# A change to a kernel

A Trainium2 kernel in raw Bass for eight cores. Each change is traced through the code before it is run; then its result is given, and at the end why.

## The inputs

From the reference program:

~~~python
kernel_name = 'mk_conv_seq_d1_conv_nchw256_8d740e'
_drawn_inputs = setup_inputs
def setup_inputs(seed: int = 0):
    np.random.seed(seed)
    _w = jnp.asarray
    def _rec_inputs():
        import jax
        import jax.numpy as jnp
        _gk = jax.random.key(seed)
        x = -0.0002091 + 1 * jax.random.normal(jax.random.fold_in(_gk, 1), (32, 256, 56, 56), jnp.float32)
        return x
    x = _rec_inputs()
    def _L0_conv_setup():
        import jax, jax.numpy as jnp
        import numpy as np
        B, C, H, W = (32, 256, 56, 56)
        WS = 7
        NH = 4
        DH = 64
        CMID = 256
        EPS = 1e-05
        def _depthwise(x, w):
            return jax.lax.conv_general_dilated(x, w, window_strides=(1, 1), padding='SAME', feature_group_count=x.shape[1], dimension_numbers=('NCHW', 'OIHW', 'NCHW'))
        key = jax.random.key(seed)
        ks = jax.random.split(key, 12)
        return {'x': jax.random.normal(ks[0], (B, C, H, W), jnp.float32), 'bn_gamma': jnp.ones((C,), jnp.float32), 'bn_beta': jnp.zeros((C,), jnp.float32), 'bn_mean': jnp.zeros((C,), jnp.float32), 'bn_var': jnp.ones((C,), jnp.float32), 'w_qk': jax.random.normal(ks[1], (2 * C, C), jnp.float32) * 0.05, 'w_v': jax.random.normal(ks[2], (CMID, C), jnp.float32) * 0.05, 'w_conv3': jax.random.normal(ks[3], (CMID, 1, 3, 3), jnp.float32) * 0.1, 'w_conv5': jax.random.normal(ks[4], (CMID, 1, 5, 5), jnp.float32) * 0.1, 'w_conv7': jax.random.normal(ks[5], (CMID, 1, 7, 7), jnp.float32) * 0.1, 'attn_w': jax.random.uniform(ks[6], (1, CMID, 1, 1), jnp.float32), 'c3_w': jax.random.uniform(ks[7], (1, CMID, 1, 1), jnp.float32), 'c5_w': jax.random.uniform(ks[8], (1, CMID, 1, 1), jnp.float32), 'c7_w': jax.random.uniform(ks[9], (1, CMID, 1, 1), jnp.float32), 'w_proj': jax.random.normal(ks[10], (C, CMID), jnp.float32) * 0.05}
    _L0_conv_all = _L0_conv_setup()
    _L0_conv_in = {k: v for k, v in _L0_conv_all.items() if k in ('bn_gamma', 'bn_beta', 'bn_mean', 'bn_var', 'w_qk', 'w_v', 'w_conv3', 'w_conv5', 'w_conv7', 'attn_w', 'c3_w', 'c5_w', 'c7_w', 'w_proj', )}
    del _L0_conv_all
    return {
        "x": x,
        "L0_conv_bn_gamma": _L0_conv_in["bn_gamma"],
        "L0_conv_bn_beta": _L0_conv_in["bn_beta"],
        "L0_conv_bn_mean": _L0_conv_in["bn_mean"],
        "L0_conv_bn_var": _L0_conv_in["bn_var"],
        "L0_conv_w_qk": _L0_conv_in["w_qk"],
        "L0_conv_w_v": _L0_conv_in["w_v"],
        "L0_conv_w_conv3": _L0_conv_in["w_conv3"],
        "L0_conv_w_conv5": _L0_conv_in["w_conv5"],
        "L0_conv_w_conv7": _L0_conv_in["w_conv7"],
        "L0_conv_attn_w": _L0_conv_in["attn_w"],
        "L0_conv_c3_w": _L0_conv_in["c3_w"],
        "L0_conv_c5_w": _L0_conv_in["c5_w"],
        "L0_conv_c7_w": _L0_conv_in["c7_w"],
        "L0_conv_w_proj": _L0_conv_in["w_proj"],
    }
def setup_inputs(seed=0):
    import zlib
    import numpy as np
    out = dict(_drawn_inputs(seed))
    spreads = {'L0_conv_bn_gamma': (1.0, 0.2),
     'L0_conv_bn_beta': (0.0, 0.1),
     'L0_conv_bn_mean': (0.0, 0.1),
     'L0_conv_bn_var': (1.0, 0.2)}
    factors = {}
    for name, (base, spread) in spreads.items():
        noise = np.random.default_rng([zlib.crc32(name.encode()), seed]).standard_normal(out[name].shape)
        drawn = base * np.exp(spread * noise) if base else spread * noise
        out[name] = jnp.asarray(drawn.astype(out[name].dtype))
    for name, factor in factors.items():
        out[name] = (out[name] * factor).astype(out[name].dtype)
    return out
~~~

## The kernel

This version passes the check below. Parts that the changes do not touch are left out, as marked.

~~~python
from contextlib import ExitStack
import concourse.bass as bass
from concourse import mybir
ALU = mybir.AluOpType
ACT = mybir.ActivationFunctionType
F32 = mybir.dt.float32
F16 = mybir.dt.float16
AX_X = mybir.AxisListType.X
NCORES = 8
P = 128
WS = 7
T = WS * WS
DH = 64
EPS = 1e-5
def window_attention_block(nc, x, w_qk_t, w_v_t, w_proj_t, bn, taps_in, out):
    B, C, HW = x.shape
    H = W = 56
    N1, N2 = H // WS, W // WS
    KC = C // P
    ROW = N2 * T
    PAD = ROW + DH - T
    PAIRS = N2 // 2
    CP = P
    T2 = 2 * T
    BANK = 512
    WB = BANK // P
    NW = N1 * N2
    CB = BANK // NW
    CSTEPS = CP // (2 * CB)
    YW = 4
    SCALE = float(DH) ** -0.5
    G2 = 13
    UP = 64.0
    UP_OUT = 8.0
    PASSES = ((0, 0), (0, 1), (1, 0))
    NP = len(PASSES)
    QUARTERS = ((0, 0), (1, 1), (0, 1), (1, 0))
    TAP_GROUPS = -(-T // WB)
    WARM_UP = 28
    ctx = ExitStack()
    with ctx:
        def sb(name, shape, dt=F32):
            return ctx.enter_context(nc.sbuf_tensor(name, shape, dt))
        def sem(name):
            return ctx.enter_context(nc.semaphore(name))
        ps = ctx.enter_context(nc.psum_tensor("ps", [P, 8, BANK], F32))
        QKB, VB, SB, OB = 0, 2, 4, 6
        QK_ORDER = (2, 3, 0, 1)
        CONVB, CONVB_LAST = (QKB, SB, QKB, SB, OB, QKB, OB, SB), (QKB, SB, VB, QKB, SB, VB, OB, SB)
        CTB = (OB, QKB)
        def conv_banks(i):
            return CONVB if i + 1 < B else CONVB_LAST
        xb = sb("xb", [P, 2, KC, HW])
        xf = sb("xf", [P, 2, KC, ROW])
        xn = sb("xn", [P, 2, 2, KC, N2, DH], F16)
        q = sb("q", [P, 2, KC, PAD], F16)
        k = sb("k", [P, 2, KC, ROW], F16)
        kd_flat = sb("kd", [P, 2 * KC * 2 * ROW], F16)
        vc = sb("vc", [P, NW * CP])
        O = sb("O", [P, 2, N1, ROW])
        taps = sb("taps", [P, 2 * CP * T2 + P - T2], F16)
        Pn = sb("Pn", [P, PAIRS, KC, 2, T])
        ph = sb("ph", [P, 2, 2, PAIRS // 2, KC, 2, DH], F16)
        pt = sb("pt", [P, 2, 2 * PAIRS * KC // 2, P], F16)
        xc_flat = sb("xc", [P, 2 * 2 * 2 * ROW], F16)
        mx = sb("mx", [P, 2, N2])
        sm = sb("sm", [P, 2, N2])
        rs = sb("rs", [P, 2, N2])
        wqk = sb("wqk", [P, 2, KC, 2 * C], F16)
        wv = sb("wv", [P, 2, KC, 2, CP], F16)
        wp = sb("wp", [P, 2, 2, C], F16)
        ident = sb("ident", [P, P])
        zero = sb("zero", [P, 1])
        bnp = sb("bnp", [P, 4, KC])
        bna = sb("bna", [P, 5, KC])
        consts = sb("consts", [P, 2, KC])
# ... lines 77 to 80 left out
        kd_rows = kd_flat[:].rearrange("p (e u o t) -> p e u o t", u=2, o=KC, e=2)
        xc = xc_flat[:].rearrange("p (u r e t) -> p u r e t", u=2, r=2, e=2)
        NS, NF = WS * G2 * WS, 2 * C
# ... lines 84 to 87 left out
        def staged(n, parts=P):
            used[0] += n
            return stage[0:parts, used[0] - n:used[0]]
        NQ, NV = KC * 2 * C, KC * 2 * CP
        w_in = staged(NQ + NV + 2 * C)
        NK = KC * (T + 25 + 9 + 3) + 2
# ... lines 94 to 128 left out
        x_second = sem("x_second_rows_loaded")
        x_loaded = sem("x_loaded")
        stored = sem("stored")
        xf_ready = sem("xf_ready")
        xn_hi = sem("xn_hi")
        xn_lo = sem("xn_lo")
        qk_done = sem("qk_done")
        qk_hi = sem("qk_hi")
        qk_lo = sem("qk_lo")
        k_spread = sem("k_spread")
        v_done = sem("v_done")
        v_hi = sem("v_hi")
        v_lo = sem("v_lo")
        s_done = sem("s_done")
        max_ready = sem("max_ready")
        s_read = sem("s_read")
        exp_ready = sem("exp_ready")
        sum_ready = sem("sum_ready")
        rec_ready = sem("rec_ready")
# ... lines 148 to 161 left out
        proj_done = sem("proj_done")
        res_done = sem("res_done")
        R1, R2, R4 = N1, 2 * N1, 4 * N1
        C2 = 2 * CSTEPS
        XC_POOL = 5
        XC_VECTOR = N1 - XC_POOL
        def xc_pool(i):
            return XC_POOL if i + 1 < B else 0
        x_v = x.rearrange("b (k p) n -> b p k n", p=P)
        out_v = out.rearrange("b (k p) n -> b p k n", p=P)
        def rows_of(t, lo, hi, a=slice(0, WS)):
            return t.rearrange("p (a i w) -> p a i w", a=WS, i=N1)[:, a, lo:hi]
        EARLY, LATE = 2 * KC, KC
        def pixels(t, r):
            v = t.rearrange("p (a i b j) -> p i j a b", a=WS, i=N1, b=WS, j=N2)
            return v[:, r]
        def tokens(t):
            return t.rearrange("p (j t) -> p j t", t=T)
        Pw = Pn[:, :, :, :, 0:T].rearrange("p (b r) o e k -> p b (r o e) k", b=2)
        S = ps[:, SB:SB + 2, 0:ROW].rearrange("p b (g k) -> p b g k", k=T)
        vq = vc[:].bitcast(F16).rearrange("p (u x c y) -> p u x c y", u=2, x=NW // YW, y=YW)
        conv = vc[0:T2].rearrange("p (h x c y) -> p h x c y", h=2, x=NW // YW, y=YW // 2)
        tap_cols = taps[:, 0:2 * CP * T2].rearrange("p (u c k) -> p u c k", u=2, c=CP)
        taps_f32 = taps[:].bitcast(F32)
        TAP_WORDS = (2 * CP * T2 + P - T2) // 2
        DVE_CLEARS, ACT_CLEARS = TAP_WORDS // 8, 2 * (TAP_WORDS // 8)
        CLEAR = TAP_WORDS // 16
        def qk_parts(u, g):
            src = ps[:, (QKB, QKB + 1, VB, VB + 1)[g], 0:ROW]
            h = QK_ORDER[g]
            return (q[:, u, h, 0:ROW] if h < KC else k[:, u, h - KC]), src
        def wqk_half(half, u):
            n = slice((1 - half) * C, (2 - half) * C)
            return wqk[:, u, :, n], w_in[:, 0:NQ].rearrange("p (k n) -> p k n", k=KC)[:, :, n]
        def window(n):
            return divmod(n, YW)
        def v_parts(u, r, b):
            x0 = (r % N1 * N2 + b * WB) // YW
            bank = (VB if r == N1 else QKB) + b
            return [(vq[:, u, x0 + x],
                     ps[:, bank, x * YW * CP:(x + 1) * YW * CP].rearrange("p (y c) -> p c y", y=YW))
                    for x in range(WB // YW)]
        def v_head(u, n, ob):
            x, y = window(n)
            return vq[:, u, x, ob * DH:(ob + 1) * DH, y]
        def p_split(u, b):
            return ph[:, b, u, :, :, :, 0:T].rearrange("p r o e k -> p (r o e) k")
        def conv_part(i, s, b):
            cps = slice((2 * s + b) * CB, (2 * s + b + 1) * CB)
            return conv[:, :, :, cps], ps[0:T2, conv_banks(i)[s] + b].rearrange("p (n h x y) -> p h x n y", n=CB, h=2, y=YW // 2)
        def tap_part(g, u, e):
            n = min(WB, T - g * WB)
            return (tap_cols[DH * e:DH * e + T, u, :, T * e + g * WB:T * e + g * WB + n],
                    ps[DH * e:DH * e + T, SB + u, 0:n * P].rearrange("p (k c) -> p c k", k=n))
        TAPS_BY_ROW = (0, 0, 2, 4, 6, 8, 10, 12, TAP_GROUPS)
        SCORES_BY_ROW = (0, 8, 12)
        SHIFT_ROWS, SUM_ROWS = (2, 3), (5, 6)
        CONV_BEFORE, CONV_BEFORE_LAST = 2, 3
        LOAD_ROWS, STORE_ROWS = range(2, 2 + EARLY), range(2 + EARLY, 2 + EARLY + KC)
        HALF = N1 // 2
        STORES = 2 * KC
        TAPS_IN_ROW = [range(*TAPS_BY_ROW[r:r + 2]) for r in range(N1)]
        block = ctx.enter_context(nc.Block())
        @block.sync
        def _(sp):
            def load(n, kc, lo, hi, a=slice(0, WS)):
                sp.dma_start(rows_of(xb[:, n % 2, kc], lo, hi, a),
                             rows_of(x_v[n][:, kc], lo, hi, a)).then_inc(x_loaded, 16)
            def store(n, kc, lo, hi):
                sp.dma_start(rows_of(out_v[n][:, kc], lo, hi), rows_of(xb[:, n % 2, kc], lo, hi)).then_inc(stored, 16)
            sp.dma_start(bnp[:], bn).then_inc(bn_loaded, 16)
            for kc in range(KC):
                sp.dma_start(rows_of(xb[:, 0, kc], 0, 1), rows_of(x_v[0][:, kc], 0, 1)).then_inc(x_first, 16)
            sp.dma_start(w_in[:, 0:NQ], w_qk_t).then_inc(wqk_loaded, 16)
            sp.dma_start(k_in, taps_in).then_inc(loads, 16)
            sp.dma_start(w_in[:, NQ:NQ + NV], w_v_t).then_inc(wv_loaded, 16)
            for kc in range(KC):
                sp.dma_start(rows_of(xb[:, 0, kc], 1, 4), rows_of(x_v[0][:, kc], 1, 4)).then_inc(x_second, 16)
            def spread_k(i, r):
                sp.wait_ge(qk_lo, i * R4 + 4 * r + KC)
                for e in range(2):
                    p = slice(DH * e, DH * (e + 1))
                    sp.dma_start(kd_rows[p, e], k[p]).then_inc(k_spread, 16)
            def turn_p(i, r):
                for b in range(2):
                    sp.wait_ge(p_lo, i * R2 + 2 * r + b + 1)
                    if r or i:
                        sp.wait_ge(pv_done, i * R1 + r)
                    sp.dma_start_transpose(pt[:, b], ph[:, b].rearrange("p u r o e k -> p (u r o e k)")).then_inc(
                        p_turned, 16)
            spread_k(0, 0)
            sp.dma_start(w_in[:, NQ + NV:], w_proj_t).then_inc(wp_loaded, 16)
            for kc in range(KC):
                sp.dma_start(rows_of(xb[:, 0, kc], 4, N1), rows_of(x_v[0][:, kc], 4, N1)).then_inc(x_loaded, 16)
            for i in range(B):
                for r in range(1, N1 + 1):
                    if i + 1 < B and r in LOAD_ROWS:
                        sp.wait_ge(s_done, i * R2 + 2 * r)
                        if i and r == LOAD_ROWS[0]:
                            sp.wait_ge(stored, (i * STORES - KC) * 16)
                        kc, part = divmod(r - LOAD_ROWS[0], 2)
                        load(i + 1, kc, 0, HALF, (slice(0, WS // 2), slice(WS // 2, WS))[part])
                    elif i and r in STORE_ROWS:
                        sp.wait_ge(s_done, i * R2 + 2 * r)
                        store(i - 1, r - STORE_ROWS[0], HALF, N1)
                    if r < N1 or i + 1 < B:
                        spread_k(i, r)
                    if i == 0 or r > 1:
                        turn_p(i, r - 1)
                if i + 1 < B:
                    if i:
                        sp.wait_ge(stored, i * STORES * 16)
                    for kc in range(KC):
                        load(i + 1, kc, HALF, N1)
                    sp.wait_ge(res_done, (i + 1) * R2 + 2 * HALF)
                    for kc in range(KC):
                        store(i, kc, 0, HALF)
                    turn_p(i, N1)
            last, cuts = B - 1, (0, 5, N1)
            for lo, hi in zip(cuts, cuts[1:]):
                for kc in range(KC):
                    sp.wait_ge(res_done, B * R2 + 2 * (hi - 1) + kc + 1)
                    sp.dma_start(rows_of(out_v[last][:, kc], lo, hi),
                                 rows_of(xb[:, last % 2, kc], lo, hi)).then_inc(stored, 16)
            sp.wait_ge(stored, (last * STORES + KC * (len(cuts) - 1)) * 16)
        @block.gpsimd
        def _(pool):
# ... lines 289 to 295 left out
            nc.gpsimd.memset(xn[:].rearrange("p u b k j t -> p (u b k j) t")[:, :, T:], 0.0).then_inc(pads_zero, 1)
            nc.gpsimd.memset(q[:].rearrange("p u o t -> p (u o) t")[:, :, ROW:], 0.0).then_inc(pads_zero, 1)
            nc.gpsimd.memset(kd_flat[:].bitcast(F32), 0.0).then_inc(pads_zero, 1)
            nc.gpsimd.memset(ph[:].rearrange("p b u r o e k -> p (b u r o e) k")[:, :, T:], 0.0).then_inc(pads_zero, 1)
            R = WS // 2
# ... lines 301 to 307 left out
            def merge_taps():
                steps = [3]
                pool.wait_ge(loads, 16)
                def then(ins):
                    steps[0] += 1
                    ins.then_inc(pool_chain, 1)
                    pool.wait_ge(pool_chain, steps[0])
                def weight(w, n):
                    flat = w.rearrange("p o a b -> p o (a b)")
                    then(nc.gpsimd.tensor_tensor(flat, flat, cw[:, n].unsqueeze(2).broadcast_to(list(flat.shape)),
                                                 ALU.mult))
# ... lines 319 to 325 left out
                one = w7[:, :, WS // 2, WS // 2]
                nc.gpsimd.tensor_tensor(one, one, ones[:].broadcast_to([P, KC]), ALU.add).then_inc(weff_ready, 1)
            def clear_taps(lo, hi):
                for at in range(lo, hi, CLEAR):
                    m = nc.gpsimd.memset(taps_f32[:, at:min(at + CLEAR, hi)], 0.0)
                m.then_inc(taps_zero, 1)
# ... lines 332 to 336 left out
            def split_xn(i, r):
                if r >= 2:
                    pool.wait_ge(v_done, i * R2 + 2 * (r - 1))
                    pool.wait_ge(qk_done, i * R4 + 4 * (r - 1))
                pool.wait_ge(xf_ready, KC * (i * R1 + r + 1))
                whole = xf[:, r % 2].rearrange("p k (j t) -> p k j t", t=T)
                high, low = (xn[:, u, r % 2, :, :, 0:T] for u in range(2))
                nc.gpsimd.tensor_tensor(high, whole, ones[:].unsqueeze(2).unsqueeze(3).broadcast_to([P, KC, N2, T]),
                                        ALU.mult).then_inc(xn_hi, 1)
                pool.wait_ge(xn_hi, i * R1 + r)
                nc.gpsimd.tensor_tensor(low, whole, high, ALU.subtract).then_inc(xn_lo, 1)
            def normalise_p(i, r):
                for b in range(2):
                    pool.wait_ge(rec_ready, i * R2 + 2 * r + b + 1)
                    nc.gpsimd.tensor_tensor(Pw[:, b], Pw[:, b], rs[:, b].unsqueeze(2).broadcast_to([P, N2, T]),
                                            ALU.mult).then_inc(p_ready, 1)
            def p_low(i, r):
                for b in range(2):
                    pool.wait_ge(p_hi, i * R2 + 2 * r + b + 1)
                    nc.gpsimd.tensor_tensor(p_split(1, b), Pw[:, b], p_split(0, b), ALU.subtract).then_inc(p_lo, 1)
            def xc_low(i, r):
                for b in range(2 if r < xc_pool(i) else 1):
                    t = slice(b * WB * T, (b + 1) * WB * T)
                    pool.wait_ge(xc_hi, i * R2 + 2 * r + b + 1)
                    nc.gpsimd.tensor_tensor(xc[:, 1, r % 2, :, t], O[:, :, r, t], xc[:, 0, r % 2, :, t],
                                            ALU.subtract).then_inc(xc_lo, 1)
# ... lines 363 to 380 left out
        def _(pe):
            def transpose_weff():
                pe.wait_ge(weff_ready, 1)
                for ob in range(KC):
                    m = nc.tensor.transpose(ps[0:T, SB, ob * P:(ob + 1) * P],
                                            w7[:, ob].rearrange("p a b -> p (a b)"), ident[:])
                m.then_inc(weff_t_done, 1)
            def build_taps(r, g):
# ... lines 389 to 394 left out
                for k in range(g * WB, min(g * WB + WB, T)):
                    a, b = k // WS, k % WS
                    for u in range(2):
                        for e in range(2):
                            to = ps[DH * e:DH * e + T, SB + u, (k % WB) * P:(k % WB + 1) * P]
                            m = nc.tensor.matmul(to.rearrange("p (o d) -> p o d", d=DH),
                                                 shift[:, b, WS - 1 - a:2 * WS - 1 - a].rearrange("p a b -> p (a b)"),
                                                 weff[:, u, :, e], start=True, stop=True)
                m.then_inc(taps_done, 1)
            def project_qk(i, r, groups):
                pe.wait_ge(xn_lo, i * R1 + r + 1)
                for g in groups:
                    if r and g < 2:
                        pe.wait_ge(v_lo, i * R2 + 2 * (r - 1) + g + 1)
                    elif r == 1:
                        pe.wait_ge(res_done, (i + 1) * R2)
                    if r and g >= 2:
                        pe.wait_ge(qk_lo, i * R4 + 4 * (r - 1) + g + 1)
                    h = QK_ORDER[g]
                    for n, (u, v) in enumerate(PASSES):
                        for kc in range(KC):
                            m = nc.tensor.matmul(tokens(qk_parts(0, g)[1]), wqk[:, u, kc, h * P:(h + 1) * P],
                                                 xn[:, v, r % 2, kc, :, 0:T], start=(n == 0 and kc == 0),
                                                 stop=(n == NP - 1 and kc == KC - 1))
                    m.then_inc(qk_done, 1)
            def project_v(i, r, b):
                pe.wait_ge(xn_lo, i * R1 + r + 1)
                pe.wait_ge(qk_lo, i * R4 + 4 * r + b + 1 + (KC if r == N1 else 0))
                bank = (VB if r == N1 else QKB) + b
                for j in range(b * WB, (b + 1) * WB):
                    for n, (u, v) in enumerate(PASSES):
                        for kc in range(KC):
                            for e in range(2):
                                m = nc.tensor.matmul(ps[DH * e:DH * (e + 1), bank, j % WB * CP:(j % WB + 1) * CP],
                                                     xn[:, u, r % 2, kc, j], wv[:, v, kc, e],
                                                     start=(n == 0 and kc == 0), stop=(n == NP - 1 and kc == KC - 1))
                m.then_inc(v_done, 1)
            def scores_start(i, r):
                pe.wait_ge(qk_lo, i * R4 + 4 * (r + 1))
                pe.wait_ge(k_spread, (i * R1 + r + 1) * 2 * 16)
                if i == 0 and r == 0:
                    pe.wait_ge(weff_lo, 1)
                if i == 0 and r < N1:
                    pe.wait_ge(taps_hi, TAPS_BY_ROW[r + 1])
                    pe.wait_ge(taps_lo, TAPS_BY_ROW[r + 1])
            def scores(i, r, g):
                p, ob, w = g // 4, g // 2 % 2, g % 2
                t = (2 * p + w) * T
                b, s = p // 2, (p % 2 * KC + ob) * T2
                if r and g % N2 == 0:
                    pe.wait_ge(s_read, i * R2 + 2 * (r - 1) + b + 1)
                for n, (u, v) in enumerate(PASSES):
                    m = nc.tensor.matmul(tokens(ps[DH * w:DH * (w + 1), SB + b, s:s + T2]), q[:, u, ob, t:t + DH],
                                         kd[:, v, ob, :, 2 * p + w], start=(n == 0), stop=(n == NP - 1))
                if g % N2 == N2 - 1:
                    m.then_inc(s_done, 1)
            def all_scores(i, r):
                scores_start(i, r)
                for g in range(2 * N2):
                    scores(i, r, g)
            def attend(i, r):
                pe.wait_ge(p_turned, (i * R1 + r + 1) * 2 * 16)
                pe.wait_ge(v_lo, i * R2 + 2 * (r + 1))
                if r:
                    pe.wait_ge(o_read, i * R2 + 2 * r)
                for j in range(N2):
                    for n, (u, v) in enumerate(PASSES):
                        for e, ob in QUARTERS:
                            rows = slice(DH * e, DH * (e + 1))
                            g, at = j // 2 % 2 * KC + ob, j % 2 * DH
                            m = nc.tensor.matmul(ps[DH * ob:DH * (ob + 1), OB + e, j * T:(j + 1) * T],
                                                 v_head(u, r * N2 + j, ob)[rows],
# ... lines 467 to 469 left out
            def convolve_bank(i, s, b):
# ... lines 471 to 479 left out
                elif first in (QKB, VB) and i + 1 < B:
                    pe.wait_ge(qk_lo, (i + 1) * R4 + 4 * (first == VB) + 2 * (first == QKB))
                elif first == OB:
                    pe.wait_ge(o_read, (i + 1) * R2)
# ... lines 484 to 491 left out
            def convolve(i, steps):
                for s in steps:
                    for b in range(2):
                        convolve_bank(i, s, b)
            def transpose_conv(i, r):
                if r == 0:
                    pe.wait_ge(conv_read, (i + 1) * CSTEPS)
                    pe.wait_ge(conv_read_b, (i + 1) * CSTEPS)
                for j in range(N2):
                    if r >= 2 and j % WB == 0:
                        pe.wait_ge(xcs_ready, i * R2 + 2 * (r - 2) + j // WB + 1)
                    x, y = window(r * N2 + j)
                    m = nc.tensor.transpose(ps[:, CTB[r % 2] + j // WB, j % WB * T2:(j % WB + 1) * T2],
                                            conv[:, y // 2, x, :, y % 2], ident[0:T2, 0:T2])
                    if j % WB == WB - 1:
                        m.then_inc(ct_done, 1)
            def project_out(i, r):
# ... lines 509 to 514 left out
                for ob in range(KC):
                    if r:
                        pe.wait_ge(res_done, (i + 1) * R2 + 2 * (r - 1) + ob + 1)
                    elif i + 1 < B:
                        pe.wait_ge(v_lo, (i + 1) * R2 + ob + 1)
                    for n, (u, v) in enumerate(PASSES):
                        for e in range(2):
# ... lines 522 to 579 left out
        def _(act):
# ... lines 581 to 587 left out
            def normalise(i, r, halves=range(KC)):
                image = i + r // N1
                if image == 0 and r == 0:
                    act.wait_ge(x_first, 16 * KC)
                elif image == 0 and r == 1:
                    act.wait_ge(x_second, 16 * KC)
                elif image == 0 and r == 4:
                    act.wait_ge(x_loaded, 16 * KC)
                elif r == N1:
                    act.wait_ge(x_loaded, (image * (EARLY + LATE)) * 16)
                elif image and r == HALF:
                    act.wait_ge(x_loaded, (KC + image * (EARLY + LATE)) * 16)
                if r >= 2:
                    act.wait_ge(xn_lo, i * R1 + r - 1)
                for kc in halves:
                    nc.scalar.activation(
                        xf[:, r % 2, kc].rearrange("p (j a b) -> p j a b", a=WS, b=WS),
                        pixels(xb[:, image % 2, kc], r % N1), ACT.Identity,
                        bias=bna[:, 3, kc:kc + 1], scale=bna[:, 2, kc:kc + 1]).then_inc(xf_ready, 1)
            def qk_high(i, r, groups):
                if r and 0 in groups:
                    act.wait_ge(s_done, i * R2 + 2 * r)
                for g in groups:
                    act.wait_ge(qk_done, i * R4 + 4 * r + g + 1)
                    nc.scalar.mul(*qk_parts(0, g), 1.0 / UP).then_inc(qk_hi, 1)
            def v_high(i, r, banks=range(2)):
                for b in banks:
                    if r == N1 and b == 0:
                        act.wait_ge(ct_done, i * R2 + 2)
                    act.wait_ge(v_done, i * R2 + 2 * r + b + 1)
                    for dst, src in v_parts(0, r, b):
                        m = nc.scalar.mul(dst, src, 1.0 / UP)
                    m.then_inc(v_hi, 1)
            def exponentials(i, r, halves=range(2)):
                for b in halves:
                    act.wait_ge(s_read, i * R2 + 2 * r + b + 1)
                    nc.scalar.activation(Pw[:, b], Pw[:, b], ACT.Exp, scale=SCALE).then_inc(exp_ready, 1)
            def p_high(i, r):
                for b in range(2):
                    act.wait_ge(p_ready, i * R2 + 2 * r + b + 1)
                    if r or i:
                        act.wait_ge(p_turned, (i * R1 + r) * 2 * 16)
                    nc.scalar.copy(p_split(0, b), Pw[:, b]).then_inc(p_hi, 1)
            def read_o(i, r):
                act.wait_ge(pv_done, i * R1 + r + 1)
                for e in range(2):
                    nc.scalar.mul(O[:, e, r], ps[:, OB + e, 0:ROW], aw[:, e:e + 1]).then_inc(o_read, 1)
            def read_conv(i, s):
                if s == 0:
                    act.wait_ge(pv_done, (i + 1) * R1)
                act.wait_ge(conv_done, i * C2 + 2 * s + 1)
                nc.scalar.mul(*conv_part(i, s, 0), 1.0 / (UP * UP_OUT)).then_inc(conv_read, 1)
            def xc_high(i, r):
                if r >= 2:
                    act.wait_ge(proj_done, i * R2 + 2 * (r - 1))
                for b in range(2):
                    act.wait_ge(xcs_ready, i * R2 + 2 * r + b + 1)
                    t = slice(b * WB * T, (b + 1) * WB * T)
                    nc.scalar.copy(xc[:, 0, r % 2, :, t], O[:, :, r, t]).then_inc(xc_hi, 1)
            def read_taps(g):
                act.wait_ge(taps_done, g + 1)
                for e in range(2):
                    m = nc.scalar.copy(*tap_part(g, 0, e))
                m.then_inc(taps_hi, 1)
            normalise(0, 0)
            act.wait_ge(wqk_loaded, 16)
            for half in range(2):
                nc.scalar.mul(*wqk_half(half, 0), UP).then_inc(wqk_hi, 1)
            act.wait_ge(wv_loaded, 16)
            nc.scalar.mul(wv[:, 0].rearrange("p k e n -> p (k e n)"), w_in[:, NQ:NQ + NV], UP).then_inc(weights_hi, 1)
            act.wait_ge(shift_drawn, 1)
            nc.scalar.copy(shift, shift_f32).then_inc(shift_ready, 1)
# ... lines 660 to 663 left out
            act.wait_ge(weff_t_done, 1)
            nc.scalar.mul(weff_flat[:, 0], ps[0:T, SB, 0:C], UP).then_inc(weff_hi, 1)
            act.wait_ge(loads, 16)
            nc.scalar.mul(aw[:], aw_in, 1.0 / UP_OUT).then_inc(aw_ready, 1)
            v_high(0, 0)
            normalise(0, 2)
            for i in range(B):
                ahead = i + 1 < B
                for r in range(1, N1 + 1):
                    taps_here = TAPS_IN_ROW[r] if i == 0 and r < N1 else ()
                    if i == 0 or r > 1:
                        exponentials(i, r - 1)
                    if r < N1 or ahead:
                        qk_high(i, r, (0, 1))
                    if i == 0 and r == 1:
                        act.wait_ge(taps_zero, 4)
                    if r < N1 and (ahead or r + 2 < N1):
                        normalise(i, r + 2, (0,))
                    if i == 0 or r > 1:
                        p_high(i, r - 1)
                    for g in taps_here[0:1]:
                        read_taps(g)
                    if r < N1 or ahead:
                        qk_high(i, r, (2, 3))
                    for g in taps_here[1:]:
                        read_taps(g)
                    if r >= 2:
                        read_o(i, r - 2)
                    if i == 0 and r == 1:
                        act.wait_ge(wp_loaded, 16)
                        nc.scalar.mul(wp[:, 0].rearrange("p e n -> p (e n)"), w_in[:, NQ + NV:],
                                      UP_OUT).then_inc(weights_hi, 1)
                    if r < N1:
                        v_high(i, r, (0,))
                        v_high(i, r, (1,))
                        if ahead or r + 2 < N1:
                            normalise(i, r + 2, (1,))
                for s in (0, 1):
                    read_conv(i, s)
                read_o(i, N1 - 1)
                for s in range(2, CSTEPS):
                    read_conv(i, s)
                if ahead:
                    v_high(i, N1, (0,))
                xc_high(i, 0)
# ... lines 709 to 719 left out
        def _(dve):
            steps = [0]
            def then(ins):
                steps[0] += 1
                ins.then_inc(chain, 1)
                dve.wait_ge(chain, steps[0])
# ... lines 726 to 729 left out
            dve.wait_ge(bn_loaded, 16)
            nc.vector.tensor_tensor(vare, var, consts[:, 0], ALU.add).then_inc(var_ready, 1)
            nc.vector.memset(taps_f32[:, 0:DVE_CLEARS], 0.0).then_inc(taps_zero, 1)
            dve.wait_ge(root_ready, 1)
            then(nc.vector.reciprocal(tmp, root))
# ... lines 735 to 739 left out
            then(nc.vector.tensor_tensor(tmp, mean, scale, ALU.mult))
            nc.vector.tensor_tensor(bias, beta, tmp, ALU.subtract).then_inc(bn_ready, 1)
            def low(dst, whole, scale, high):
                return nc.vector.scalar_tensor_tensor(out=dst, in0=whole, scalar=scale, in1=high, op0=ALU.mult,
                                                      op1=ALU.subtract)
            def weights_low(n):
                w, cols, up = ((wv, slice(NQ, NQ + NV), UP), (wp, slice(NQ + NV, NQ + NV + 2 * C), UP_OUT))[n]
                dve.wait_ge(weights_hi, n + 1)
                names = "abc"[:len(w.shape) - 2]
                flat = f"p {' '.join(names)} -> p ({' '.join(names)})"
                low(w[:, 1].rearrange(flat), w_in[:, cols], up, w[:, 0].rearrange(flat)).then_inc(weights_lo, 1)
            whole = xf[:, 0].rearrange("p k (j t) -> p k j t", t=T)
            high0, low0 = (xn[:, u, 0, :, :, 0:T] for u in range(2))
            dve.wait_ge(ident_ready, 1)
            for kc in range(KC):
                dve.wait_ge(xf_ready, kc + 1)
                then(nc.vector.tensor_tensor(high0[:, kc], whole[:, kc],
                                             ones[:].unsqueeze(2).broadcast_to([P, N2, T]), ALU.mult))
                m = nc.vector.tensor_tensor(low0[:, kc], whole[:, kc], high0[:, kc], ALU.subtract)
            m.then_inc(xn_lo, 1)
            for half in range(2):
                dve.wait_ge(wqk_hi, half + 1)
                high, w = wqk_half(half, 0)
                low(wqk_half(half, 1)[0], w, UP, high).then_inc(wqk_lo, 1)
            nc.vector.memset(sm[:], 0.0).then_inc(res_done, R2)
            def qk_low(i, r, groups):
                for g in groups:
                    dve.wait_ge(qk_hi, i * R4 + 4 * r + g + 1)
                    low(*qk_parts(1, g), 1.0 / UP, qk_parts(0, g)[0]).then_inc(qk_lo, 1)
            def v_low(i, r, banks=range(2)):
                for b in banks:
                    dve.wait_ge(v_hi, i * R2 + 2 * r + b + 1)
                    for (dst, src), (high, _) in zip(v_parts(1, r, b), v_parts(0, r, b)):
                        m = low(dst, src, 1.0 / UP, high)
                    m.then_inc(v_lo, 1)
            def softmax_shift(i, r, halves=range(2)):
                for b in halves:
                    n = i * R2 + 2 * r + b + 1
                    dve.wait_ge(s_done, n)
                    nc.vector.tensor_reduce(mx[:, b], S[:, b], AX_X, ALU.max).then_inc(max_ready, 1)
                    dve.wait_ge(max_ready, n)
                    if r or i:
                        dve.wait_ge(p_lo, n - 2)
                    nc.vector.tensor_tensor(Pw[:, b], S[:, b], mx[:, b].unsqueeze(2).broadcast_to([P, N2, T]),
                                            ALU.subtract).then_inc(s_read, 1)
            def softmax_sum(i, r, halves=range(2)):
                for b in halves:
                    n = i * R2 + 2 * r + b + 1
                    dve.wait_ge(exp_ready, n)
                    nc.vector.tensor_reduce(sm[:, b], Pw[:, b], AX_X, ALU.add).then_inc(sum_ready, 1)
                    dve.wait_ge(sum_ready, n)
                    nc.vector.reciprocal(rs[:, b], sm[:, b]).then_inc(rec_ready, 1)
            def read_conv(i, s):
                if s == 0:
                    dve.wait_ge(pv_done, (i + 1) * R1)
                dve.wait_ge(conv_done, i * C2 + 2 * s + 2)
                dst, src = conv_part(i, s, 1)
                nc.vector.tensor_scalar(dst, src, 1.0 / (UP * UP_OUT), None, ALU.mult).then_inc(conv_read_b, 1)
            def combine(i, r):
                if r == 0:
                    dve.wait_ge(o_read, (i + 1) * R2)
                for b in range(2):
                    dve.wait_ge(ct_done, i * R2 + 2 * r + b + 1)
                    t = slice(b * WB * T, (b + 1) * WB * T)
                    o = O[:, :, r, t].rearrange("p e (j q) -> p e j q", q=T)
                    nc.vector.tensor_tensor(
                        o, ps[:, CTB[r % 2] + b, 0:WB * T2].rearrange("p (j e q) -> p e j q", j=WB, e=2), o,
                        ALU.add).then_inc(xcs_ready, 1)
            def xc_low(i, r):
                t = slice(WB * T, 2 * WB * T)
                dve.wait_ge(xc_hi, i * R2 + 2 * r + 2)
                nc.vector.tensor_tensor(xc[:, 1, r % 2, :, t], O[:, :, r, t], xc[:, 0, r % 2, :, t],
                                        ALU.subtract).then_inc(xc_lo_b, 1)
            def residual(i, r):
                for ob in range(KC):
                    dve.wait_ge(proj_done, i * R2 + 2 * r + ob + 1)
                    px = pixels(xb[:, i % 2, ob], r)
                    nc.vector.tensor_tensor(px, ps[:, VB + ob, 0:ROW].rearrange("p (j a b) -> p j a b", a=WS, b=WS),
                                            px, ALU.add).then_inc(res_done, 1)
            def read_taps(g):
                dve.wait_ge(taps_done, g + 1)
                for e in range(2):
                    m = nc.vector.tensor_copy(*tap_part(g, 1, e))
                m.then_inc(taps_lo, 1)
            weights_low(0)
            qk_low(0, 0, (0, 1))
            qk_low(0, 0, (2, 3))
            dve.wait_ge(weff_hi, 1)
            low(weff_flat[:, 1], ps[0:T, SB, 0:C], UP, weff_flat[:, 0]).then_inc(weff_lo, 1)
            v_low(0, 0)
            softmax_shift(0, 0)
            for i in range(B):
                ahead = i + 1 < B
                for r in range(1, N1 + 1):
                    taps_here = TAPS_IN_ROW[r] if i == 0 and r < N1 else ()
                    if i == 0 or r > 1:
                        softmax_sum(i, r - 1)
# ... lines 837 to 871 left out
def kernel(x, L0_conv_bn_gamma, L0_conv_bn_beta, L0_conv_bn_mean, L0_conv_bn_var, L0_conv_w_qk, L0_conv_w_v,
# ... lines 873 to 878 left out
    B, C, H, W = x.shape
    KC = C // P
    BC = B // NCORES
    def halves(a):
        a = np.asarray(a)
        return np.ascontiguousarray(np.moveaxis(a.reshape(KC, P, *a.shape[1:]), 0, 1))
# ... lines 885 to 900 left out
    args = [nc.dram_tensor(f"in_{n}", a.shape, mybir.dt.from_np(a.dtype), kind="ExternalInput").ap()
            for n, a in arrays.items()]
    out = nc.dram_tensor("out_x", (BC, C, H * W), F32, kind="ExternalOutput").ap()
# ... lines 904 to 909 left out
~~~

## The check

Each version is built for the chip and then run in the instruction-level simulator with its race detector on. The run must end, and the outputs must be finite and agree with the reference within bounds. A version can fail by a data race, a semaphore race, a deadlock, NaN or inf, wrong values, a read of memory that it has not written, or a refusal by the build. The simulator fills memory that was never written with NaN and refuses most reads of bytes that still belong to an earlier tile.

## Change 1, to the kernel above

~~~diff
--- before.py
+++ after.py
@@ -21,7 +21,8 @@
     PAD = ROW + DH - T
     PAIRS = N2 // 2
     CP = P
-    T2 = 2 * T
+    T1 = T + 1
+    T2 = 2 * T1
     BANK = 512
     WB = BANK // P
     NW = N1 * N2
@@ -54,7 +55,6 @@
         xf = sb("xf", [P, 2, KC, ROW])
         xn = sb("xn", [P, 2, 2, KC, N2, DH], F16)
         q = sb("q", [P, 2, KC, PAD], F16)
-        k = sb("k", [P, 2, KC, ROW], F16)
         kd_flat = sb("kd", [P, 2 * KC * 2 * ROW], F16)
         vc = sb("vc", [P, NW * CP])
         O = sb("O", [P, 2, N1, ROW])
@@ -135,7 +135,6 @@
         qk_done = sem("qk_done")
         qk_hi = sem("qk_hi")
         qk_lo = sem("qk_lo")
-        k_spread = sem("k_spread")
         v_done = sem("v_done")
         v_hi = sem("v_hi")
         v_lo = sem("v_lo")
@@ -173,8 +172,10 @@
             return t.rearrange("p (a i w) -> p a i w", a=WS, i=N1)[:, a, lo:hi]
         EARLY, LATE = 2 * KC, KC
         def pixels(t, r):
-            v = t.rearrange("p (a i b j) -> p i j a b", a=WS, i=N1, b=WS, j=N2)
+            v = t.rearrange("p (a i b j) -> p i a b j", a=WS, i=N1, b=WS, j=N2)
             return v[:, r]
+        def in_pixel_order(t):
+            return t.rearrange("p (j a b) -> p a b j", a=WS, b=WS)
         def tokens(t):
             return t.rearrange("p (j t) -> p j t", t=T)
         Pw = Pn[:, :, :, :, 0:T].rearrange("p (b r) o e k -> p b (r o e) k", b=2)
@@ -186,10 +187,13 @@
         TAP_WORDS = (2 * CP * T2 + P - T2) // 2
         DVE_CLEARS, ACT_CLEARS = TAP_WORDS // 8, 2 * (TAP_WORDS // 8)
         CLEAR = TAP_WORDS // 16
+        def qk_psum(g):
+            return ps[:, (QKB, QKB + 1, VB, VB + 1)[g], 0:ROW]
         def qk_parts(u, g):
-            src = ps[:, (QKB, QKB + 1, VB, VB + 1)[g], 0:ROW]
-            h = QK_ORDER[g]
-            return (q[:, u, h, 0:ROW] if h < KC else k[:, u, h - KC]), src
+            src, h = qk_psum(g), QK_ORDER[g]
+            if h < KC:
+                return [(q[:, u, h, 0:ROW], src)]
+            return [(kd_rows[DH * e:DH * (e + 1), e, u, h - KC], src[DH * e:DH * (e + 1)]) for e in range(2)]
         def wqk_half(half, u):
             n = slice((1 - half) * C, (2 - half) * C)
             return wqk[:, u, :, n], w_in[:, 0:NQ].rearrange("p (k n) -> p k n", k=KC)[:, :, n]
@@ -211,7 +215,7 @@
             return conv[:, :, :, cps], ps[0:T2, conv_banks(i)[s] + b].rearrange("p (n h x y) -> p h x n y", n=CB, h=2, y=YW // 2)
         def tap_part(g, u, e):
             n = min(WB, T - g * WB)
-            return (tap_cols[DH * e:DH * e + T, u, :, T * e + g * WB:T * e + g * WB + n],
+            return (tap_cols[DH * e:DH * e + T, u, :, T1 * e + g * WB:T1 * e + g * WB + n],
                     ps[DH * e:DH * e + T, SB + u, 0:n * P].rearrange("p (k c) -> p c k", k=n))
         TAPS_BY_ROW = (0, 0, 2, 4, 6, 8, 10, 12, TAP_GROUPS)
         SCORES_BY_ROW = (0, 8, 12)
@@ -237,11 +241,6 @@
             sp.dma_start(w_in[:, NQ:NQ + NV], w_v_t).then_inc(wv_loaded, 16)
             for kc in range(KC):
                 sp.dma_start(rows_of(xb[:, 0, kc], 1, 4), rows_of(x_v[0][:, kc], 1, 4)).then_inc(x_second, 16)
-            def spread_k(i, r):
-                sp.wait_ge(qk_lo, i * R4 + 4 * r + KC)
-                for e in range(2):
-                    p = slice(DH * e, DH * (e + 1))
-                    sp.dma_start(kd_rows[p, e], k[p]).then_inc(k_spread, 16)
             def turn_p(i, r):
                 for b in range(2):
                     sp.wait_ge(p_lo, i * R2 + 2 * r + b + 1)
@@ -249,7 +248,6 @@
                         sp.wait_ge(pv_done, i * R1 + r)
                     sp.dma_start_transpose(pt[:, b], ph[:, b].rearrange("p u r o e k -> p (u r o e k)")).then_inc(
                         p_turned, 16)
-            spread_k(0, 0)
             sp.dma_start(w_in[:, NQ + NV:], w_proj_t).then_inc(wp_loaded, 16)
             for kc in range(KC):
                 sp.dma_start(rows_of(xb[:, 0, kc], 4, N1), rows_of(x_v[0][:, kc], 4, N1)).then_inc(x_loaded, 16)
@@ -264,8 +262,6 @@
                     elif i and r in STORE_ROWS:
                         sp.wait_ge(s_done, i * R2 + 2 * r)
                         store(i - 1, r - STORE_ROWS[0], HALF, N1)
-                    if r < N1 or i + 1 < B:
-                        spread_k(i, r)
                     if i == 0 or r > 1:
                         turn_p(i, r - 1)
                 if i + 1 < B:
@@ -413,7 +409,7 @@
                     h = QK_ORDER[g]
                     for n, (u, v) in enumerate(PASSES):
                         for kc in range(KC):
-                            m = nc.tensor.matmul(tokens(qk_parts(0, g)[1]), wqk[:, u, kc, h * P:(h + 1) * P],
+                            m = nc.tensor.matmul(tokens(qk_psum(g)), wqk[:, u, kc, h * P:(h + 1) * P],
                                                  xn[:, v, r % 2, kc, :, 0:T], start=(n == 0 and kc == 0),
                                                  stop=(n == NP - 1 and kc == KC - 1))
                     m.then_inc(qk_done, 1)
@@ -431,7 +427,6 @@
                 m.then_inc(v_done, 1)
             def scores_start(i, r):
                 pe.wait_ge(qk_lo, i * R4 + 4 * (r + 1))
-                pe.wait_ge(k_spread, (i * R1 + r + 1) * 2 * 16)
                 if i == 0 and r == 0:
                     pe.wait_ge(weff_lo, 1)
                 if i == 0 and r < N1:
@@ -440,11 +435,11 @@
             def scores(i, r, g):
                 p, ob, w = g // 4, g // 2 % 2, g % 2
                 t = (2 * p + w) * T
-                b, s = p // 2, (p % 2 * KC + ob) * T2
+                b, s = p // 2, (p % 2 * KC + ob) * 2 * T
                 if r and g % N2 == 0:
                     pe.wait_ge(s_read, i * R2 + 2 * (r - 1) + b + 1)
                 for n, (u, v) in enumerate(PASSES):
-                    m = nc.tensor.matmul(tokens(ps[DH * w:DH * (w + 1), SB + b, s:s + T2]), q[:, u, ob, t:t + DH],
+                    m = nc.tensor.matmul(tokens(ps[DH * w:DH * (w + 1), SB + b, s:s + 2 * T]), q[:, u, ob, t:t + DH],
                                          kd[:, v, ob, :, 2 * p + w], start=(n == 0), stop=(n == NP - 1))
                 if g % N2 == N2 - 1:
                     m.then_inc(s_done, 1)
@@ -601,7 +596,7 @@
                     act.wait_ge(xn_lo, i * R1 + r - 1)
                 for kc in halves:
                     nc.scalar.activation(
-                        xf[:, r % 2, kc].rearrange("p (j a b) -> p j a b", a=WS, b=WS),
+                        in_pixel_order(xf[:, r % 2, kc]),
                         pixels(xb[:, image % 2, kc], r % N1), ACT.Identity,
                         bias=bna[:, 3, kc:kc + 1], scale=bna[:, 2, kc:kc + 1]).then_inc(xf_ready, 1)
             def qk_high(i, r, groups):
@@ -609,7 +604,9 @@
                     act.wait_ge(s_done, i * R2 + 2 * r)
                 for g in groups:
                     act.wait_ge(qk_done, i * R4 + 4 * r + g + 1)
-                    nc.scalar.mul(*qk_parts(0, g), 1.0 / UP).then_inc(qk_hi, 1)
+                    for dst, src in qk_parts(0, g):
+                        m = nc.scalar.mul(dst, src, 1.0 / UP)
+                    m.then_inc(qk_hi, 1)
             def v_high(i, r, banks=range(2)):
                 for b in banks:
                     if r == N1 and b == 0:
@@ -687,7 +684,8 @@
                         qk_high(i, r, (2, 3))
                     for g in taps_here[1:]:
                         read_taps(g)
-                    if r >= 2:
+                    late_o = len(taps_here) > 0
+                    if r >= 2 and not late_o:
                         read_o(i, r - 2)
                     if i == 0 and r == 1:
                         act.wait_ge(wp_loaded, 16)
@@ -696,6 +694,8 @@
                     if r < N1:
                         v_high(i, r, (0,))
                         v_high(i, r, (1,))
+                        if r >= 2 and late_o:
+                            read_o(i, r - 2)
                         if ahead or r + 2 < N1:
                             normalise(i, r + 2, (1,))
                 for s in (0, 1):
@@ -765,7 +765,9 @@
             def qk_low(i, r, groups):
                 for g in groups:
                     dve.wait_ge(qk_hi, i * R4 + 4 * r + g + 1)
-                    low(*qk_parts(1, g), 1.0 / UP, qk_parts(0, g)[0]).then_inc(qk_lo, 1)
+                    for (dst, src), (high, _) in zip(qk_parts(1, g), qk_parts(0, g)):
+                        m = low(dst, src, 1.0 / UP, high)
+                    m.then_inc(qk_lo, 1)
             def v_low(i, r, banks=range(2)):
                 for b in banks:
                     dve.wait_ge(v_hi, i * R2 + 2 * r + b + 1)
@@ -803,7 +805,7 @@
                     t = slice(b * WB * T, (b + 1) * WB * T)
                     o = O[:, :, r, t].rearrange("p e (j q) -> p e j q", q=T)
                     nc.vector.tensor_tensor(
-                        o, ps[:, CTB[r % 2] + b, 0:WB * T2].rearrange("p (j e q) -> p e j q", j=WB, e=2), o,
+                        o, ps[:, CTB[r % 2] + b, 0:WB * T2].rearrange("p (j e q) -> p e j q", j=WB, e=2)[:, :, :, 0:T], o,
                         ALU.add).then_inc(xcs_ready, 1)
             def xc_low(i, r):
                 t = slice(WB * T, 2 * WB * T)
@@ -814,8 +816,7 @@
                 for ob in range(KC):
                     dve.wait_ge(proj_done, i * R2 + 2 * r + ob + 1)
                     px = pixels(xb[:, i % 2, ob], r)
-                    nc.vector.tensor_tensor(px, ps[:, VB + ob, 0:ROW].rearrange("p (j a b) -> p j a b", a=WS, b=WS),
-                                            px, ALU.add).then_inc(res_done, 1)
+                    nc.vector.tensor_tensor(px, in_pixel_order(ps[:, VB + ob, 0:ROW]), px, ALU.add).then_inc(res_done, 1)
             def read_taps(g):
                 dve.wait_ge(taps_done, g + 1)
                 for e in range(2):
~~~

### Trace

1. Inventory of the diff, in order.
   - `T1 = T + 1 = 50`, `T2 = 2 * T1 = 100` (was 98).
   - Buffer `k` and semaphore `k_spread` are removed.
   - `pixels` now yields (a, b, j), and `in_pixel_order` is new.
   - `qk_psum` is new. `qk_parts` returns a list, and its k entries point into `kd_rows`, one per partition half.
   - `tap_part` places its columns at `T1 * e`.
   - SP loses `spread_k`, and `scores_start` loses the `k_spread` wait.
   - `project_qk` takes its output from `qk_psum`, and `scores` spells its width `2 * T`.
   - `normalise` and `residual` use the new element order. `qk_high` and `qk_low` loop over parts.
   - ACT moves `read_o(i, r - 2)` after `v_high` in rows that read taps.
   - `combine` slices `0:T` out of 50.

2. Space. `k` held 2·2·392·2 = 3136 bytes. `taps` goes from 2·128·98+30 = 25118 to 2·128·100+28 = 25628 halfwords, +1020 bytes. The printed tensors add up as follows: xb 50176, xf 6272, xn 8192, q 3256, kd 6272, vc 32768, O 25088, taps 51256, Pn 3136, ph 4096, pt 4096, xc 6272, mx/sm/rs 192, wqk 4096, wv 2048, wp 2048, ident 512, small ones 92. The sum is 209868, against about 208 KiB usable by the Trainium skill's SBUF page. Allocations in the left-out lines are unseen, but the change is a net decrease of 2116.

3. Shape and overlap of the k destination. `kd_rows` is (e u o t) with t = 392. For g=0, h=2, the parts are `kd_rows[0:64, 0, u, 0]` from PSUM partitions 0..63 and `kd_rows[64:128, 1, u, 0]` from 64..127. The removed DMA copied `k[p]`, shaped (u, o, t), to `kd_rows[p, e]`, so the same bytes receive the same values. The other e blocks keep the zeros of `memset(kd_flat...)`. ACT and DVE each write from start partitions 0 or 64, source and destination alike. DVE's `low` has one PSUM input and one SBUF input in the same quadrant. Legal.

4. Could ACT overwrite kd while PE still reads it for the previous row? `qk_high(i, r, (0, 1))` begins with `act.wait_ge(s_done, i * R2 + 2 * r)`. With i=0, r=1 it waits 2, which is both increments of row 0. With i=0, r=8 it waits 16. With i=3, r=7 it waits 62. Matmuls complete in program order by the TensorE page, so the increments at g=7 and g=15 cover all reads. DVE writes its low half after `qk_hi`. Closed, in both halves.

5. Could PE read kd before it is written? `scores_start` keeps `qk_lo >= i * R4 + 4 * (r + 1)`. For r=0 this is 4, so all four groups are complete in both high and low. `m.then_inc` sits on the second part, and ACT and VectorE queues are strict FIFO. `k_spread` had only this one waiter.

6. Is the first kd write ordered after the Pool memset of kd? SP previously had no `pads_zero` wait, only `qk_lo >= 2`. ACT now writes after `qk_done >= 1`. In ACT's printed order `act.wait_ge(shift_drawn, 1)` stands ahead of the left-out lines where the first `qk_high` must lie. The shift is apparently drawn by Pool in the left-out lines after the memsets. That increment is not printed, so this remains the least visible ordering. The wait stands in front of every kd write if the increment follows the memsets, as the printed layout suggests.

7. Did `spread_k` waits order something else on SP? Early loads keep their `s_done` and `stored` waits. Stores of rows 4..7 at r=6, 7 wait `s_done`, behind PE's `res_done (i+1)*R2` in `project_qk` at r==1. The late loads come after `turn_p(i, 7)`, whose `p_lo` wait needs ACT's iteration 8. That is past the ACT wait on `x_loaded` 96 (for image 1) at iteration 6, so a late increment cannot meet that wait. For an early load at r=2, the removed wait was `qk_lo` of row 1, which `s_done >= i*16 + 4` already implies. Nothing lost.

8. Pixel order. `pixels` gives [P, a, b, j], and `in_pixel_order` turns (j a b) into [P, a, b, j] with strides 7, 1, 49. Source and destination in `normalise` agree, as do the three operands of `residual`. Each is at most three free dims. The in-place `px` has identical patterns as input and output. Values are unchanged.

9. Taps with 100 columns. The e=0 tokens go to columns 0..48 and the e=1 tokens to 50..98; columns 49 and 99 stay cleared. The last group g=12 has n=1, and its e=1 column is 98. TAP_WORDS = 12814, DVE_CLEARS = 1601, ACT_CLEARS = 3202, CLEAR = 800; the word count is exact because 25628 is even. A 128-wide read at channel 255 would end at 25500+128 = 25628, the end of the row. Part of convolve_bank is left out, so its operand is not claimed.

10. After the convolution. `conv = vc[0:100]`, and `conv_part` reads `ps[0:100]`. Rows 49 and 99 come from zero weights. The transpose takes `ident[0:100, 0:100]` and writes 100 columns at j%4·100, ending at 400 of 512. `combine` views 400 as j=4, e=2, q=50, reorders to [P, 2, 4, 50] and slices to [P, 2, 4, 49], matching `o`. The q order is intact.

11. Other users of the old T2. `scores` uses s = (p%2·2+ob)·98 with width 98, and the last ends at 392 = ROW, so `S` and its (g k) split remain right. No other printed use needs 98.

12. Does the moved `read_o` deadlock? It applies for i=0, r=2..7. At r=2, ACT now needs `v_done` of row 2 before it reads O row 0. PE's `attend(0, 1)` waits `o_read >= 2`. A cycle needs PE to run `attend(r-1)` before `project_v(r)`. PE's main loop is left out. However, `read_o(i, r - 2)` sat in iteration r, and row r-1 of P is normalised, split and turned only during iteration r. That points to `attend(r-1)` in iteration r+1, after `project_v(r)`. `v_high(r)` itself waits only on `v_done`, and `v_done` needs `xn_lo` and `qk_lo`, both available earlier. No cycle shows in the printed lines. Bank OB is still protected by `o_read`, and `combine` still waits for (i+1)·16.

13. Part loops and banks. `qk_low` for g waits `qk_hi >= g+1`, the increment of ACT's second part, so ACT and DVE never touch that bank together. PE's `project_qk` and `project_v` rewrite the bank only after `v_lo`, `qk_lo` or `res_done`.

14. Weighing. No fault was found. The riskiest new access is the direct ACT write into `kd_rows`: reuse is closed by `act.wait_ge(s_done, i * R2 + 2 * r)`, and reading by `pe.wait_ge(qk_lo, i * R4 + 4 * (r + 1))`. The remaining risks are the unseen PE order around `attend` and the start-up ordering behind the kd memset. The forecast is that the version will pass.

Verdict before the run: it passes the check (chance of passing: 87 in 100).

### Result

The version failed with a semaphore race.

~~~text
SemaphoreRace: Activation (I-12686) waits for semaphore $129 x_loaded >= 32, which can be met by SP (I-61) (incremented it to 16), SP (I-62) (incremented it to 32) and also by SP (I-62) (incremented it to 32), SP (I-68) (incremented it to 48): on hardware the wait may pass after either.
~~~

## Trying a fix

Activation's wait `x_loaded >= 32` is `normalise(0, 4)`, run in iteration 2. SP I-61 and I-62 load rows 4 to 7 of image 0. Counting `turn_p(0, 0)` as I-63 to I-66 and the `s_done` wait as I-67, I-68 is image 1's first early load. Its wait `s_done >= 4` shows neither that Activation passed its wait nor that I-61 landed. Removing `spread_k` set this off: `s_done` used to need `k_spread` from DMAs issued behind I-61 and I-62, whose strongly ordered increments follow earlier writes (the Trainium skill's DMA page). Step 7 checked only the 96 wait. SP must see all earlier loads before the first early load; there one wait covers every early load. Later images get the same wait at 128 and 224 rather than leaning on `stored`.

~~~diff
--- before.py
+++ after.py
@@ -256,6 +256,8 @@
                     if i + 1 < B and r in LOAD_ROWS:
                         sp.wait_ge(s_done, i * R2 + 2 * r)
-                        if i and r == LOAD_ROWS[0]:
-                            sp.wait_ge(stored, (i * STORES - KC) * 16)
+                        if r == LOAD_ROWS[0]:
+                            sp.wait_ge(x_loaded, (KC + i * (EARLY + LATE)) * 16)
+                            if i:
+                                sp.wait_ge(stored, (i * STORES - KC) * 16)
                         kc, part = divmod(r - LOAD_ROWS[0], 2)
                         load(i + 1, kc, 0, HALF, (slice(0, WS // 2), slice(WS // 2, WS))[part])
~~~

Before image i+1's first early load, exactly KC + 6i loads have been issued on `x_loaded`, so the new wait counts all of them and the next increment is ordered after those that Activation counted. No deadlock arises, since those DMAs are already issued. The 96 wait stays closed through `p_lo`. No space is added. What remains is a second fault hidden behind this one, such as the start-up order of the `kd_flat` memset or the moved `read_o`. Chance of passing: 85 in 100.

The patched version passed the check.

In the passing run the detector reported no `x_loaded` race. The patched version was not run on a chip. At i=0 the wait holds the first early load until the loads of rows 4 to 7 have landed, which cures the fault and gives up only their possible overlap. For i of 1 and 2 the wait is likely more order than needed, since `stored` stands beside it. No run tested those images alone.

## Why change 1 failed

The deciding rule is in the message and the Trainium skill's DMA page: DMAs in flight on one semaphore can fill each other's count. Before the change, `pe.wait_ge(k_spread, ...)` in row 1's `scores_start` protected these lines, because `s_done` >= 4 then stood behind DMAs queued after both loads. PE's main loop is left out, so that row 1's scores run behind `scores_start` is read from `all_scores` and the wait's count. A chip could pass with three increments from one engine and one from another, and read rows not yet landed (not run).

The trace in hindsight. Step 7 went wrong. It asked what `spread_k` ordered on SP, answered that `s_done >= i*16 + 4` "already implies" the `qk_lo` wait, and concluded "Nothing lost". It treated only the wait as an ordering and assumed that the completion of the removed DMAs carried none.

The step tested the threshold 96 against the late loads and never the first one, 32. Listing the printed increments of `x_loaded` in SP order (two initial loads, then the load at i=0, r=2) and asking what holds the third back shows only `s_done` >= 4 and the row 0 `p_lo` waits, none of which needs the first two. The patched version puts a wait on `x_loaded` itself there.

Step 5's "`k_spread` had only this one waiter" is true, but it was used only for the kd data and missed this second role. The byte counts of step 2 recount correctly.

To carry over. When a change removes DMAs and the wait on their semaphore, list every later increment of each other semaphore on that issuing queue, and check for each threshold, the first included, that something still holds the next DMA back until the counted ones have landed or the waiting engine has passed its wait.
